# A change to a kernel

A Trainium2 kernel in raw Bass. Each change is traced through the code before it is run; then its result is given, and at the end why.

## The inputs

From the reference program:

~~~python
kernel_name = 'mk_xattn_ffn_d2_seqx_r4_8e1316'
~~~

The reference program's inputs, by name, type and shape:

~~~text
x: float32 [16, 112, 256]
ctx_1024: float32 [16, 375, 256]
mask_1x1xSxS2_ff0: float32 [1, 1, 112, 375]
mask_BxS_bk1: bool [16, 112]
L0_xattn_wq: float32 [256, 256]
L0_xattn_wk: float32 [256, 256]
L0_xattn_wv: float32 [256, 256]
L0_xattn_wo: float32 [256, 256]
L0_ffn_wr: float32 [8, 256]
L0_ffn_w1: float32 [8, 256, 1024]
L0_ffn_b1: float32 [8, 1024]
L0_ffn_w2: float32 [8, 1024, 256]
L0_ffn_b2: float32 [8, 256]
L1_ffn_gate_w: float32 [256, 8]
L1_ffn_w1: float32 [8, 256, 1024]
L1_ffn_w2: float32 [8, 1024, 256]
L1_ffn_w3: float32 [8, 256, 1024]
~~~

## The kernel

This version passes the check below. Parts that the changes do not touch are left out, as marked.

~~~python
from contextlib import ExitStack
import concourse.bass as bass
from concourse import mybir
F32 = mybir.dt.float32
F32R = mybir.dt.float32r
I32 = mybir.dt.int32
U8 = mybir.dt.uint8
ALU = mybir.AluOpType
ACT = mybir.ActivationFunctionType
AX = mybir.AxisListType
B, S, D, KEYS = 16, 112, 256, 375
H, HD = 16, 16
E, F = 8, 1024
T = B * S
CAP = 560
ROWS = E * CAP
DUMP = ROWS
CAPX = T
ROWS2 = E * CAPX
RW, RW_ID = 268, 264
KC = 125
# ... lines 22 to 29 stand in the diff
        self.owner, self.value, self.needed = owner, None, False
class Engine:
    def __init__(self, sem):
        self.sem, self.queue, self.blocks, self.main = sem, [], [], None
    def __call__(self, fn, *waits):
        t = Token(self)
        for w in waits:
            if w is not None:
                w.needed = True
        self.queue.append((fn, [w for w in waits if w is not None], t))
# ... lines 40 to 43 left out
        self.queue = []
# ... lines 45 to 47 left out
        for _, _, t in (self.main or self.queue) + [i for q in self.blocks for i in q]:
# ... lines 49 to 80 left out
def build_kernel(nc, x, ctx_n, ctx_t, mask, bmask, wq, wk, wv, wo, wrt, w1, b1, w2, b2, gw, v1, v2, v3, const, out):
    top = ExitStack()
    with top:
        def sb(name, shape, dt=F32, at=top):
            return at.enter_context(nc.sbuf_tensor(name, shape, dt))
        names = iter(range(1000))
        def sem():
            return top.enter_context(nc.semaphore(f"sem{next(names)}"))
        def slot():
            return Slot(sem())
        PE, VE, SC, PO, SP = (Engine(sem()) for _ in range(5))
        ps = top.enter_context(nc.psum_tensor("ps", [128, 8, 512], F32))
        xg_d = nc.dram_tensor("xg_scratch", [ROWS, D], F32)
        y_d = nc.dram_tensor("y_scratch", [ROWS + 128, D], F32)
        xg2_d = nc.dram_tensor("xg2_scratch", [ROWS2 + 128, RW], F32)
        cst = sb("cst", [128, C_N])
        XF = sb("X", [128, B, D])
# ... lines 98 to 108 stand in the diff
        posc = sb("posc", [S, B])
        zero = sb("zero", [128, 1, RW])
        R = {n: sb("r_" + n, [S, B, E]) for n in ("a", "b", "s1", "s2", "m", "l2", "tot", "pfx", "pg", "d")}
        m1 = sb("m1", [S, B, 1])
        m2 = sb("m2", [S, B, 1])
        g1 = sb("g1", [S, B, 1])
        g2 = sb("g2", [S, B, 1])
        tq = sb("tq", [S, B, 1])
        d1 = sb("d1", [S, B], I32)
        d2 = sb("d2", [S, B], I32)
        toki = sb("toki", [S, B], I32)
        ident = cst[:, C_ID:C_ID + 128]
# ... lines 121 to 125 left out
        def copy(e, o, i):
            return e.activation(o, i, ACT.Copy) if isinstance(e, bass.BassScalarEngine) else e.tensor_copy(o, i)
        def halves(hi, lo, src, first, second, *waits):
            t = first(lambda e: copy(e, hi, src), *waits)
# ... lines 130 to 132 left out
        A = ExitStack()
        wst = sb("wst", [128, 3, 2, D], at=A)
        wqh, wql, wkh, wkl, wvh, wvl = (sb("w_" + n, [128, 2, D], F32R, at=A) for n in ("qh", "ql", "kh", "kl", "vh", "vl"))
        wos = sb("wos", [128, 4, D], at=A)
        negm = sb("negm", [S, KEYS], at=A)
        CT = sb("CT", [128, 3, 2, KP], at=A)
        CH = sb("CH", [128, 2, 2, KP], F32R, at=A)
        CL = sb("CL", [128, 2, 2, KP], F32R, at=A)
        XH = sb("XH", [128, 2, S], F32R, at=A)
        XL = sb("XL", [128, 2, S], F32R, at=A)
        QS = sb("QS", [128, 2 * S], at=A)
        QSH = sb("QSH", [128, 2 * S], F32R, at=A)
        QSL = sb("QSL", [128, 2 * S], F32R, at=A)
        QH = sb("QH", [128, 2, H, S], F32R, at=A)
        QL = sb("QL", [128, 2, H, S], F32R, at=A)
        KH = sb("KH", [128, 2, 2, KP], F32R, at=A)
        KL = sb("KL", [128, 2, 2, KP], F32R, at=A)
        VV = sb("VV", [KC, 2, 3, H, 32], at=A)
        NS = sb("NS", [S, 4, KEYS], at=A)
# ... lines 152 to 158 stand in the diff
        s_ct = [slot() for _ in range(3)]
        ct_free = [None] * 3
        def load_ct(b, *waits):
            return s_ct[b % 3](SP, lambda e: e.dma_start(
                CT[:, b % 3, :, 0:KEYS], ctx_t[b].rearrange("(k p) n -> p k n", p=128)), *waits)
        t_w = {}
        t_ct = {0: load_ct(0)}
        for i, (sl, n, src, hi, lo) in enumerate(((s_w, "q", wq, wqh, wql), (s_w2, "k", wk, wkh, wkl), (s_w3, "v", wv, wvh, wvl))):
            t = sl(SP, lambda e, i=i, src=src: e.dma_start(wst[:, i, :, :], src.rearrange("(k p) n -> p k n", p=128)))
            _, t_w[n] = halves(hi[:], lo[:], wst[:, i, :, :], SC, VE, t)
        t_mask = s_w4(SP, lambda e: e.dma_start(negm[:], mask))
        t_ct[1] = load_ct(1)
        t_ct[2] = load_ct(2)
        t_z = PO(lambda e: e.memset(wos[:], 0.0))
        t_wo = [s_wo[j](SP, lambda e, j=j: e.dma_start(
            wos[32 * j:32 * j + 16, :, :], wo.rearrange("(g j d) n -> j d g n", g=4, j=4)[j]), t_z)
            for j in range(4)]
        t_wr = s_w5(SP, lambda e: e.dma_start(wrs[:], wrt.rearrange("(k p) n -> p k n", p=128)))
        t_gw = s_w6(SP, lambda e: e.dma_start(gws[:], gw.rearrange("(k p) n -> p k n", p=128)))
# ... lines 178 to 184 stand in the diff
        t_tok = PO(lambda e: e.iota(toki[:], [[S, B]], base=0, channel_multiplier=1))
        t_tok = PO(lambda e: e.tensor_copy(XN[:, :, RW_ID].bitcast(I32), toki[:]), t_tok, t_pad)
        t_negm = VE(lambda e: e.tensor_scalar(negm[:], negm[:], -1.0, None, ALU.mult), t_mask)
        t_posc = VE(lambda e: e.tensor_scalar(posc[:], bms[:], -1.0, 1.0, ALU.mult, ALU.add), t_bm)
        t_posc = VE(lambda e: e.tensor_scalar(posc[:], posc[:], NEG_BIG, None, ALU.mult), t_posc)
        s_z = [slot() for _ in range(4)]
        zt = {}
        def clear(i, dst, wd, pitch, ex, *waits):
            v = dst.ap()[ex * pitch:(ex + 1) * pitch, :].rearrange("(p c) d -> p c d", p=S)
            zt[i] = s_z[i](SP, lambda e: e.dma_start(v, zero[0:S, :, 0:wd].broadcast_to([S, pitch // S, wd])),
                           zt.get(i), *waits)
# ... lines 196 to 202 stand in the diff
            a = VE(lambda e: e.bn_aggr(out=st2[:, i, :], in_=st6[:, i, :]), a, old)
            a = PO(lambda e: e.tensor_scalar(rs[:, i:i + 1], st2[:, i, 1:2], EPS, None, ALU.add), a, old)
            return i, PO(lambda e: e.tensor_tensor(rs[:, i:i + 1], rs[:, i:i + 1], epsm[:, 1:2], ALU.pow), a, t_eps)
        def ln_apply(b, i, ready):
            a = VE(lambda e: e.tensor_scalar(XN[:, b, 0:D], X[:, b, :], st2[:, i, 0:1], rs[:, i:i + 1],
# ... lines 208 to 222 stand in the diff
            for k in range(2):
# ... lines 224 to 234 stand in the diff
            i, bk, free = bank()
            for k in range(2):
                t = PE(lambda e, k=k: e.matmul(ps[0:S, bk, 0:E], XT[:, j, k, :], w[:, k, :], start=k == 0, stop=k == 1),
                       t_xt, free, t_wt)
            xt_free[j] = t
            t = VE(lambda e: e.tensor_copy(lg[:, b, :], ps[0:S, bk, 0:E]), t)
            give(i, t)
            return t
        def mm3(out_ap, pairs, *waits):
            steps = [(l[x_], r[y_]) for l, r in pairs for x_, y_ in ((0, 0), (0, 1), (1, 0))]
            for n, (l, r) in enumerate(steps):
                t = PE(lambda e, n=n, l=l, r=r: e.matmul(out_ap, l, r, start=n == 0, stop=n == len(steps) - 1), *waits)
            return t
        flat = lambda v: v.rearrange("p b e -> p (b e)")
        def route(b0, nb, layer, ready, result):
# ... lines 250 to 261 left out
            for src, mx, mxv, sel in ((L, M1, m1, r["s1"]), (r["l2"], M2, m2, r["s2"])):
                if sel is r["s2"]:
                    t = VE(lambda e: e.scalar_tensor_tensor(out=flat(r["l2"]), in0=flat(r["s1"]), scalar=-3.0e38,
                                                            in1=flat(L), op0=ALU.mult, op1=ALU.add), t)
                t = red(mx, src, ALU.max, t)
                yield
                t = tt(sel, src, bc(mxv), ALU.is_equal, t)
                t = tt(sel, sel, bce(C_RANK), ALU.mult, t)
                yield
                t = red(TQ, sel, ALU.max, t)
# ... lines 272 to 277 stand in the diff
            c = PE(lambda e: e.matmul(ps[0:S, bk, 256:256 + nb * E], cst[0:S, C_ONE:C_ONE + S], flat(r["m"]), start=True,
                                      stop=True), t_m, free)
            c = tot = VE(lambda e: e.tensor_copy(flat(r["tot"]), ps[0:S, bk, 256:256 + nb * E]), c)
            c = VE(lambda e: e.tensor_copy(flat(r["pg"]), ps[0:S, bk, 0:nb * E]), c)
            give(i, c)
            if layer == 0:
                t = tt(TQ, M2, M1, ALU.subtract, t_m)
                e1 = SC(lambda e: e.activation(G2, TQ, ACT.Exp), t)
                yield
# ... lines 287 to 290 left out
            else:
                for G, thr_t, base in ((G1, m1, L), (G2, m2, r["l2"])):
# ... lines 293 to 306 left out
                    x_ = SC(lambda e: e.activation(r["b"], r["b"], ACT.Exp), t)
# ... lines 308 to 351 left out
            dst, bound, wd, z = ((xg_d, ROWS, D, 0), (xg2_d, ROWS2, RW, 1))[layer]
# ... lines 353 to 360 left out
                    result["n"] += 1
        s_sc = [slot() for _ in range(8)]
        class Steps:
            def __init__(self):
                self.list = []
            def advance(self, n):
                for _ in range(n):
                    if self.list and next(self.list[0], "end") == "end":
                        self.list.pop(0)
# ... lines 370 to 443 stand in the diff
            b, h = divmod(n, H)
            u, g = b % 2, h // 8
            sdone[n] = mm3(ps[0:S, n % 3, 0:KP], [((QH[:, u, h, :], QL[:, u, h, :]), (KH[:, u, g, :], KL[:, u, g, :]))],
# ... lines 447 to 463 stand in the diff
            g = (n0 % H) // 4
            for c in range(3):
                for j in range(4):
                    n = n0 + j
# ... lines 468 to 552 stand in the diff
        NR, NSTG = 10, 4
        WG = sb("WG", [128, NSTG, 1024], at=G)
        WH = sb("WH", [128, NR, 1024], F32R, at=G)
        WL = sb("WL", [128, NR, 1024], F32R, at=G)
        B1 = sb("B1", [128, E, 8], at=G)
        B2 = sb("B2", [S, 2, D], at=G)
        F1 = ExitStack()
        bufs = {}
        def expert_buffers(n):
            at = ExitStack()
            bufs["XG"] = sb("XG" + n, [S, 2, 5, RW], at=at)
            bufs["XH"] = sb("XGH" + n, [128, 2, CAP], F32R, at=at)
            bufs["XL"] = sb("XGL" + n, [128, 2, CAP], F32R, at=at)
# ... lines 566 to 572 stand in the diff
            for k in range(2):
                chunks.append(w1[ex, k * 128:(k + 1) * 128, :])
            for k in range(2):
                chunks.append(w2[ex, k * 512:(k + 1) * 512, :].rearrange("(k p) f -> p k f", p=128))
        for ex in range(E):
            for v in (v1, v3):
                for k in range(2):
                    chunks.append(v[ex, k * 128:(k + 1) * 128, :])
            for k in range(2):
# ... lines 582 to 588 stand in the diff
                src = chunks[n]
                dst = WG[:, n % NSTG, :]
                if len(src.shape) == 3:
                    dst = dst.rearrange("p (k f) -> p k f", k=4)
                w = phase_a_end[:2] if n < NSTG else [split[n - NSTG]]
                loaded[n] = s_stg[n % NSTG](SP, lambda e: e.dma_start(dst, src), *w)
                return True
        def feed(limit):
            while load_chunk():
                pass
            for _ in range(limit):
# ... lines 600 to 602 left out
                free = used.get(n - NR)
                _, t = halves(WH[:, n % NR, :], WL[:, n % NR, :], WG[:, n % NSTG, :], SC, (PO if n % 4 == 3 else VE),
                              loaded[n], free, *(phase_a_end if n < NR else ()))
                split[n] = t
                load_chunk()
        s_b1, s_b2, s_xg = slot(), [slot(), slot()], [slot(), slot()]
        s_add = [slot() for _ in range(10)]
        s_yo = [slot() for _ in range(10)]
        def weight(c, lo, hi):
            return WH[:, c % NR, lo:hi], WL[:, c % NR, lo:hi]
        def experts(layer, ready, adds_after):
# ... lines 614 to 620 stand in the diff
            un, yn = 0, 0
            adds = list(adds_after)
            ytoks = []
            def load_x(ex):
                u = ex % 2
                t_xg[ex] = s_xg[u](SP, lambda e: e.dma_start(
                    XG[:, u, :, 0:wd], src.ap()[ex * pitch:ex * pitch + CAP, :].rearrange("(c p) d -> p c d", p=S)),
                    *(xg_free[u] or ()), *ready)
                if layer == 0:
                    t_b2[ex] = s_b2[u](SP, lambda e: e.dma_start(B2[:, u, :], b2[ex:ex + 1, :].broadcast_to([S, D])),
                                       b2_free[u], *ready)
            def transposes(ex):
                u = ex % 2
                t = None
                for c0 in (0, 2, 4):
                    nc_ = min(2, 5 - c0)
                    i, bk, free = bank()
# ... lines 638 to 644 left out
                    _, t2 = halves(XH_[:, :, o_], XL_[:, :, o_], v, SC, VE, t, xgt_free)
# ... lines 646 to 650 left out
            xt = transposes(0)
            for ex in range(E):
# ... lines 653 to 655 left out
                c0 = base + per * ex
                for f in range(8):
                    for hf in range(2):
# ... lines 659 to 679 left out
                        _, ht = halves(HH[:, f, cols], HL[:, f, cols], g, VE, VE, a, ht_free)
# ... lines 681 to 684 left out
                for k in range(per - 2):
                    used[c0 + k] = xgt_free
                if ex + 1 < E:
                    xt = transposes(ex + 1)
                for c in range(5):
                    bk = 4 + yn % 2
                    yn += 1
                    m = mm3(ps[0:S, bk, 0:D], [
# ... lines 693 to 699 stand in the diff
                                                                            ALU.add), m, t_b2[ex], y_free[yi])
                        ytoks.append(s_yo[n](SP, lambda e, ex=ex, c=c, yi=yi: e.dma_start(
                            y_d.ap()[ex * CAP + c * S:ex * CAP + (c + 1) * S, :], YY[:, yi, :]), v))
                    else:
                        v = VE(lambda e, c=c, bk=bk, u=u, ex=ex, yi=yi: e.tensor_scalar(
                            YY[:, yi, :], ps[0:S, bk, 0:D], XG[:, u, c, D + ex:D + ex + 1], None, ALU.mult), m, y_free[yi])
                        ytoks.append(s_add[n](PO, lambda e, c=c, u=u, yi=yi: e.indirect_dma_start(
                            out=out2, out_offset=bass.IndirectOffsetOnAxis(ap=XG[:, u, c, RW_ID:RW_ID + 1].bitcast(I32), axis=0),
# ... lines 708 to 715 left out
                if layer == 0:
                    b2_free[u] = v
                else:
                    adds = ytoks[-5:]
                    xg_free[u] = adds
            return ytoks[-10:]
        bx = expert_buffers("0")
        t_b1 = s_b1(SP, lambda e: e.dma_start(B1[:], b1), *phase_a_end)
        feed(NR)
# ... lines 725 to 818 stand in the diff
        cj = cst[:, C_J:C_J + NJ]
        cjb = cj.unsqueeze(2).broadcast_to([128, NJ, E])
        je = lambda v: v.unsqueeze(1).broadcast_to([128, NJ, E])
        t = VE(lambda e: e.tensor_tensor(ov["n"][0:1, :], R["pfx"][0:1, B - 1, :], R["tot"][0:1, B - 1, :], ALU.add),
               r1["last"], r1["tot"])
        i, bk, free = bank()
        t = PE(lambda e: e.matmul(ps[:, bk, 0:E], cst[0:1, C_ONE:C_ONE + 128], ov["n"][0:1, :], start=True, stop=True), t, free)
        t = VE(lambda e: e.tensor_copy(ov["n"][:], ps[:, bk, 0:E]), t)
# ... lines 827 to 830 left out
        t = VE(lambda e: e.tensor_copy(ov["end"][:], ov["nb"][:]), t)
        for ex in range(1, E):
# ... lines 833 to 837 left out
        t = VE(lambda e: e.tensor_reduce(ov["ex"][:].unsqueeze(2), ov["t"][:], AX.X, ALU.add), t)
        t = VE(lambda e: e.tensor_scalar(ov["ex"][:], ov["ex"][:], float(E - 1), 128.0, ALU.min, ALU.mult), t)
# ... lines 840 to 843 left out
        for dst, v in (("row", "b"), ("lim", "c")):
# ... lines 845 to 860 left out
        WA, WB = WG[:, 0:2, :], WG[:, 2:4, :]
        def rows(dst, src, idx, *waits):
            return lambda s: s(PO, lambda e: e.indirect_dma_start(
                out=dst, out_offset=None, in_=src, in_offset=bass.IndirectOffsetOnAxis(ap=idx, axis=0)), *waits)
# ... lines 865 to 867 left out
        def ov_x(j, *waits):
            return rows(XO, xg2_d.ap()[:, :], ov["rowi"][:, j:j + 1], t_ov, z_x2, *waits)(s_ov[3])
# ... lines 870 to 872 left out
        def ov_block(j, tw, tw2, tx, prev):
            a, m, y, sc = prev
            i, bk, free = bank()
# ... lines 876 to 896 left out
            sc = s_ov[4](PO, lambda e: e.indirect_dma_start(
# ... lines 898 to 905 left out
        for j in range(1, NJ):
            for q in (PE, SC, VE, PO):
                q.next_block()
            _, m, y, sc = prev
# ... lines 910 to 922 left out
        def _(e):
            SP.play(e)
        @block.gpsimd
        def _(e):
            PO.play(e, ov["flag"])
        @block.scalar
        def _(e):
            SC.play(e, ov["flag"])
        @block.vector
        def _(e):
            VE.play(e, ov["flag"])
        @block.tensor
        def _(e):
            PE.play(e, ov["flag"])
def constants():
    import numpy as np
    c = np.zeros((128, C_N), np.float32)
    p = np.arange(128)
# ... lines 941 to 949 stand in the diff
    c[:, C_CAP2:C_CAP2 + 8] = CAPX * np.arange(8)
    c[:, C_I:C_I + NI] = CAP + 128 * np.arange(NI)
    c[:, C_J:C_J + NJ] = np.arange(NJ)
    c[:, C_P] = p
    return c
def kernel(x, ctx_1024, mask_1x1xSxS2_ff0, mask_BxS_bk1, L0_xattn_wq, L0_xattn_wk, L0_xattn_wv, L0_xattn_wo,
           L0_ffn_wr, L0_ffn_w1, L0_ffn_b1, L0_ffn_w2, L0_ffn_b2, L1_ffn_gate_w, L1_ffn_w1, L1_ffn_w2, L1_ffn_w3):
    import numpy as np
# ... lines 958 to 977 left out
~~~

## The check

Each version is built for the chip and then run in the instruction-level simulator with its race detector on. The run must end, and the outputs must be finite and agree with the reference within bounds. A version can fail by a data race, a semaphore race, a deadlock, NaN or inf, wrong values, a read of memory that it has not written, or a refusal by the build. The simulator fills memory that was never written with NaN and refuses most reads of bytes that still belong to an earlier tile.

## Change 1, to the kernel above

~~~diff
--- before.py
+++ after.py
@@ -22,8 +22,8 @@
 KP = 376
 NEG_BIG = 1.0e9
 EPS = 1e-5
-C_ID, C_TRI, C_ONE, C_SH, C_HM, C_RANK, C_CAP, C_CAP2, C_I, C_J, C_P, C_N = \
-    0, 128, 240, 368, 496, 504, 512, 520, 528, 538, 558, 559
+C_ID, C_TRI, C_ONE, C_SH, C_HM, C_RANK, C_CAP, C_CAP2, C_I, C_J, C_P, C_G, C_N = \
+    0, 128, 240, 368, 496, 504, 512, 520, 528, 538, 558, 560, 564
 NI, NJ = 10, 20
 class Token:
     def __init__(self, owner):
@@ -98,11 +98,11 @@
         XNF = sb("XN", [128, B, RW])
         X, XN = XF[0:S], XNF[0:S]
         lg = sb("lg", [S, B, E])
-        st6 = sb("st6", [S, 4, 6])
-        st2 = sb("st2", [S, 4, 2])
-        rs = sb("rs", [S, 4])
+        st6 = sb("st6", [S, 8, 6])
+        st2 = sb("st2", [S, 8, 2])
+        rs = sb("rs", [S, 8])
         epsm = sb("epsm", [S, 2])
-        XT = sb("XT", [128, 2, 2, S])
+        XT = sb("XT", [128, 4, 2, S])
         wrs = sb("wrs", [128, 2, E])
         gws = sb("gws", [128, 2, E])
         bms = sb("bms", [S, B], U8)
@@ -152,7 +152,8 @@
         MN = sb("MN", [S, 4], at=A)
         PP = sb("PP", [S, 4, KEYS], at=A)
         PT = sb("PT", [KC, 8, 3 * S], at=A)
-        OT = sb("OT", [128, 4 * S], at=A)
+        SM = sb("SM", [S, 2, H], at=A)
+        RT = sb("RT", [H, 4, S], at=A)
         OR = sb("OR", [128, 4 * S], at=A)
         s_w, s_w2, s_w3, s_w4, s_w5, s_w6, s_w7 = (slot() for _ in range(7))
         s_wo = [slot() for _ in range(4)]
@@ -178,7 +179,7 @@
         t_bm = s_w7(SP, lambda e: e.dma_start(bms[:], bmask))
         t_eps = PO(lambda e: e.memset(epsm[:, 1:2], -0.5))
         t_cpad = PO(lambda e: e.memset(CT[:, :, :, KEYS:KP], 0.0))
-        t_ones = PO(lambda e: e.memset(VV[:, :, :, :, 16:32], 1.0))
+        t_ones = PO(lambda e: e.memset(VV[:, :, :, :, 16:32], 0.0))
         t_zero = PO(lambda e: e.memset(zero[:], 0.0))
         t_zero1 = PO(lambda e: e.memset(zero[:, :, RW_ID:RW_ID + 1], 1.0), t_zero)
         t_pad = PO(lambda e: e.memset(XN[:, :, RW_ID:RW], 0.0))
@@ -196,7 +197,7 @@
         ln_n = [0]
         ln_free = {}
         def ln_stats(b, ready):
-            i = ln_n[0] % 4
+            i = ln_n[0] % 8
             ln_n[0] += 1
             old = ln_free.get(i)
             a = VE(lambda e: e.bn_stats(out=st6[:, i, :], in_=X[:, b, :]), ready, old)
@@ -208,15 +209,13 @@
                                              ALU.subtract, ALU.mult), ready)
             ln_free[i] = a
             return a
-        misc = {"n": 0, 0: None, 1: None}
-        MB = (6, 7)
+        banks = [(6, None), (7, None)]
         def bank():
-            i = misc["n"] % 2
-            misc["n"] += 1
-            return i, MB[i], misc[i]
-        def give(i, t):
-            misc[i] = t
-        xt_free = [None, None]
+            bk, t = banks.pop(0)
+            return bk, bk, t
+        def give(bk, t):
+            banks.append((bk, t))
+        xt_free = [None] * 4
         xt_n = [0]
         def transposed(b, ready):
             i, bk, free = bank()
@@ -224,11 +223,11 @@
                 t = PE(lambda e, k=k: e.transpose(ps[:, bk, k * S:(k + 1) * S], XN[:, b, k * 128:(k + 1) * 128],
                                                   ident[0:S, 0:S]), ready, free, t_cst)
             return i, ps[:, bk, 0:2 * S].rearrange("p (k s) -> p k s", k=2), t
-        def x_transposed(b, ready):
-            j = xt_n[0] % 2
+        def x_transposed(b, ready, scale=1.0):
+            j = xt_n[0] % 4
             xt_n[0] += 1
             i, src, t = transposed(b, ready)
-            t = SC(lambda e: e.activation(XT[:, j, :, :], src, ACT.Copy), t, xt_free[j])
+            t = SC(lambda e: e.activation(XT[:, j, :, :], src, ACT.Copy, scale=scale), t, xt_free[j])
             give(i, t)
             return j, t
         def router(b, w, j, t_xt, t_wt):
@@ -272,6 +271,8 @@
                 t = tt(sel, sel, bc(tq), ALU.is_equal, t)
                 yield
             t_m = tt(r["m"], r["s1"], r["s2"], ALU.add, t)
+            while not banks:
+                yield
             i, bk, free = bank()
             c = PE(lambda e: e.matmul(ps[0:S, bk, 0:nb * E], cst[0:S, C_TRI:C_TRI + S], flat(r["m"]), start=True, stop=True),
                    t_m, free)
@@ -370,74 +371,78 @@
             def finish(self):
                 while self.list:
                     self.advance(1)
+        class Together(Steps):
+            def advance(self, n=1):
+                for _ in range(n):
+                    self.list = [g for g in self.list if next(g, "end") != "end"]
         ln = {}
+        prep = {}
+        qs_free, x_free, on_free, rt_free = [None], [None], [None], [None]
+        qz_free, kt_free, v_free, ch_free, sm_free = ([None] * 2 for _ in range(5))
         def ln1(b):
             i, t = ln_stats(b, t_x)
+            yield
             ln[b] = ln_apply(b, i, t)
-        ln1(0)
-        prep = {}
-        qs_free, x_free, o_free = [None], [None], [None]
-        qz_free, kt_free, v_free, ch_free = [None] * 2, [None] * 2, [None] * 2, [None] * 2
-        wr_x = {}
-        def prep_x(b):
+        def prepare(b):
             u = b % 2
             th = SC(lambda e: e.activation(CH[:, u, :, :], CT[:, b % 3, :, :], ACT.Copy), t_ct[b], t_cpad, ch_free[u])
+            yield
             tl = PO(lambda e: e.tensor_tensor(CL[:, u, :, :], CT[:, b % 3, :, :], CH[:, u, :, :], ALU.subtract),
                     th, ch_free[u])
-            prep[b, "c"] = tl
             if b + 3 < B:
                 t_ct[b + 3] = load_ct(b + 3, tl)
             i, src, t = transposed(b, ln[b])
+            yield
             h_ = SC(lambda e: e.activation(XH[:], src, ACT.Copy), t, x_free[0])
+            yield
             l_ = VE(lambda e: e.tensor_tensor(XL[:], src, XH[:], ALU.subtract), h_, x_free[0])
             give(i, l_)
-            prep[b, "x"] = l_
-        def prep_q(b):
+            yield
             i, bk, free = bank()
             for g in range(2):
                 m = mm3(ps[:, bk, g * S:(g + 1) * S],
                         [((wqh[:, k, g * 128:(g + 1) * 128], wql[:, k, g * 128:(g + 1) * 128]), (XH[:, k, :], XL[:, k, :]))
-                         for k in range(2)], prep[b, "x"], free, t_w["q"])
+                         for k in range(2)], l_, free, t_w["q"])
             x_free[0] = m
-            u = b % 2
-            q = SC(lambda e: e.activation(QS[:], ps[:, bk, 0:2 * S], ACT.Copy), m, qs_free[0])
+            yield
+            q = SC(lambda e, bk=bk: e.activation(QS[:], ps[:, bk, 0:2 * S], ACT.Copy), m, qs_free[0])
             give(i, q)
             h_ = PO(lambda e: e.tensor_copy(QSH[:], QS[:]), q)
             l_ = PO(lambda e: e.tensor_tensor(QSL[:], QS[:], QSH[:], ALU.subtract), h_)
-            for dst, src in ((QH, QSH), (QL, QSL)):
+            for dst, src_ in ((QH, QSH), (QL, QSL)):
                 for g in range(2):
-                    z = PO(lambda e, g=g, dst=dst, src=src: e.tensor_tensor(
+                    z = PO(lambda e, g=g, dst=dst, src_=src_: e.tensor_tensor(
                         dst[:, u, 8 * g:8 * g + 8, :],
-                        src[:, g * S:(g + 1) * S].bitcast(F32).unsqueeze(1).broadcast_to([128, 8, S]),
+                        src_[:, g * S:(g + 1) * S].bitcast(F32).unsqueeze(1).broadcast_to([128, 8, S]),
                         cst[:, C_HM:C_HM + 8].unsqueeze(2).broadcast_to([128, 8, S]), ALU.mult), l_, qz_free[u], t_cst)
             qs_free[0] = z
             prep[b, "q"] = z
-        def prep_k(b, g):
-            i, bk, free = bank()
-            u = b % 2
-            m = mm3(ps[:, bk, 0:KP],
-                    [((wkh[:, k, g * 128:(g + 1) * 128], wkl[:, k, g * 128:(g + 1) * 128]),
-                      (CH[:, u, k, :], CL[:, u, k, :])) for k in range(2)], free, t_w["k"], prep[b, "c"])
-            h_ = SC(lambda e: e.activation(KH[:, u, g, :], ps[:, bk, 0:KP], ACT.Copy), m, kt_free[u])
-            l_ = VE(lambda e: e.tensor_tensor(KL[:, u, g, :], ps[:, bk, 0:KP], KH[:, u, g, :], ALU.subtract),
-                    h_, kt_free[u])
-            give(i, l_)
-            prep[b, "k", g] = l_
-        def prep_v(b, cs):
-            i, bk, free = bank()
-            u = b % 2
-            for n, c in enumerate(cs):
-                m = mm3(ps[0:KC, bk, n * D:(n + 1) * D],
+            yield
+            for g in range(2):
+                i, bk, free = bank()
+                m = mm3(ps[:, bk, 0:KP],
+                        [((wkh[:, k, g * 128:(g + 1) * 128], wkl[:, k, g * 128:(g + 1) * 128]),
+                          (CH[:, u, k, :], CL[:, u, k, :])) for k in range(2)], free, t_w["k"], tl)
+                yield
+                h_ = SC(lambda e, g=g, bk=bk: e.activation(KH[:, u, g, :], ps[:, bk, 0:KP], ACT.Copy), m, kt_free[u])
+                yield
+                l_ = VE(lambda e, g=g, bk=bk: e.tensor_tensor(KL[:, u, g, :], ps[:, bk, 0:KP], KH[:, u, g, :],
+                                                              ALU.subtract), h_, kt_free[u])
+                give(i, l_)
+                prep[b, "k", g] = l_
+            yield
+            for c in range(3):
+                i, bk, free = bank()
+                m = mm3(ps[0:KC, bk, 0:D],
                         [((CH[:, u, k, c * KC:(c + 1) * KC], CL[:, u, k, c * KC:(c + 1) * KC]),
-                          (wvh[:, k, :], wvl[:, k, :])) for k in range(2)], free, t_w["v"], prep[b, "c"])
-            t = SC(lambda e: copy(
-                e, VV[:, b % 2, cs[0]:cs[0] + len(cs), :, 0:HD],
-                ps[0:KC, bk, 0:len(cs) * D].rearrange("p (c h d) -> p c h d", c=len(cs), h=H)),
-                m, v_free[b % 2], t_ones)
-            give(i, t)
-            prep[b, "v", cs[0]] = t
-            if cs[0] == 2:
-                ch_free[u] = m
+                          (wvh[:, k, :], wvl[:, k, :])) for k in range(2)], free, t_w["v"], tl)
+                yield
+                t = SC(lambda e, c=c, bk=bk: e.activation(
+                    VV[:, u, c, :, 0:HD], ps[0:KC, bk, 0:D].rearrange("p (h d) -> p h d", h=H), ACT.Copy),
+                    m, v_free[u], t_ones)
+                give(i, t)
+            ch_free[u] = m
+            prep[b, "v"] = t
         sdone, rdone, edone, tdone, cdone, pvdone = {}, {}, {}, {}, {}, {}
         ofree = [None]
         def head_s(n):
@@ -447,17 +452,22 @@
                            prep[b, "q"], prep[b, "k", g], rdone.get(n - 3))
             if h == H - 1:
                 qz_free[u] = kt_free[u] = sdone[n]
+        def head_min(n):
             rdone[n] = VE(lambda e: e.tensor_tensor_reduce(
                 out=NS[:, n % 4, :], in0=ps[0:S, n % 3, 0:KEYS], in1=negm[:], scale=1.0, scalar=3.0e38,
                 op0=ALU.add, op1=ALU.min, accum_out=MN[:, n % 4:n % 4 + 1]), sdone[n], edone.get(n - 4), t_negm)
-            edone[n] = SC(lambda e: e.activation(PP[:, n % 4, :], NS[:, n % 4, :], ACT.Exp,
-                                                 bias=MN[:, n % 4:n % 4 + 1], scale=-1.0), rdone[n], tdone.get(n - 4))
+        def head_exp(n):
+            u, h = n // H % 2, n % H
+            edone[n] = SC(lambda e: e.activation(PP[:, n % 4, :], NS[:, n % 4, :], ACT.Exp, bias=MN[:, n % 4:n % 4 + 1],
+                                                 scale=-1.0, accum_out=SM[:, u, h:h + 1]), rdone[n], tdone.get(n - 4),
+                          sm_free[u])
         def head_t(n):
             for c in range(3):
                 tdone[n] = PE(lambda e, c=c: e.transpose(ps[0:KC, 3 + n % 2, c * S:(c + 1) * S],
                                                          PP[:, n % 4, c * KC:(c + 1) * KC], ident[0:S, 0:S]),
                               edone[n], cdone.get(n - 2))
-            cdone[n] = (SC if n % 8 in (1, 3, 6) else VE)(
+        def head_copy(n):
+            cdone[n] = (VE if n % 4 == 1 else SC)(
                 lambda e: copy(e, PT[:, n % 8, :], ps[0:KC, 3 + n % 2, 0:3 * S]), tdone[n], pvdone.get(n - 8))
         def head_pv(n0):
             b = n0 // H
@@ -468,85 +478,84 @@
                     t = PE(lambda e, c=c, j=j, n=n: e.matmul(
                         ps[32 * j:32 * j + 32, 5, g * S:(g + 1) * S], VV[:, b % 2, c, n % H, :],
                         PT[:, n % 8, c * S:(c + 1) * S], start=c == 0, stop=c == 2),
-                        cdone[n], ofree[0], prep[b, "v", 0], prep[b, "v", 2])
+                        *(cdone[n0 + j] for j in range(4)), ofree[0], prep[b, "v"])
             for j in range(4):
                 pvdone[n0 + j] = t
             if g == 3:
                 v_free[b % 2] = t
         fin = {}
-        ot_free = [None]
-        on_free = [None]
-        st = {}
-        def post1(b):
-            ofree[0] = st["ot"] = SC(lambda e: e.activation(OT[:], ps[:, 5, 0:4 * S], ACT.Copy), pvdone[b * H + 15], ot_free[0])
-        def post2(b):
+        def finish(b):
+            u = b % 2
+            r = VE(lambda e: e.reciprocal(SM[:, u, :], SM[:, u, :]), edone[b * H + 15])
+            yield
             i, bk, free = bank()
-            m = PE(lambda e: e.matmul(ps[:, bk, 0:4 * S], cst[:, C_SH:C_SH + 128], OT[:], start=True, stop=True),
-                   st["ot"], free)
-            r = VE(lambda e: e.reciprocal(OR[:], ps[:, bk, 0:4 * S]), m, on_free[0])
+            t = PE(lambda e, bk=bk: e.transpose(ps[0:H, bk, 0:S], SM[:, u, :], ident[0:S, 0:S]), r, free)
+            sm_free[u] = t
+            yield
+            r = VE(lambda e, bk=bk: e.tensor_tensor(
+                RT[:], ps[0:H, bk, 0:S].unsqueeze(1).broadcast_to([H, 4, S]),
+                cst[0:H, C_G:C_G + 4].unsqueeze(2).broadcast_to([H, 4, S]), ALU.mult), t, rt_free[0])
             give(i, r)
-            ot_free[0] = st["or"] = PO(lambda e: e.tensor_tensor(OR[:], OR[:], OT[:], ALU.mult), r)
-        def post3(b):
-            i, bk2, free = bank()
+            yield
+            i, bk, free = bank()
+            m = PE(lambda e, bk=bk: e.matmul(ps[:, bk, 0:4 * S], cst[0:H, C_SH:C_SH + 128],
+                                             RT[:].rearrange("h g s -> h (g s)"), start=True, stop=True), r, free)
+            rt_free[0] = m
+            yield
+            r = SC(lambda e, bk=bk: e.activation(OR[:], ps[:, bk, 0:4 * S], ACT.Copy), m, on_free[0])
+            give(i, r)
+            while b * H + 15 not in pvdone:
+                yield
+            r = VE(lambda e: e.tensor_tensor(OR[:], ps[:, 5, 0:4 * S], OR[:], ALU.mult), r, pvdone[b * H + 15])
+            ofree[0] = r
+            yield
+            i, bk, free = bank()
             for g in range(4):
-                m = PE(lambda e, g=g: e.matmul(ps[0:S, bk2, 0:D], OR[:, g * S:(g + 1) * S], wos[:, g, :],
-                                               start=g == 0, stop=g == 3), st["or"], free, *t_wo)
+                m = PE(lambda e, g=g, bk=bk: e.matmul(ps[0:S, bk, 0:D], OR[:, g * S:(g + 1) * S], wos[:, g, :],
+                                                      start=g == 0, stop=g == 3), r, free, *t_wo)
             on_free[0] = m
-            a = VE(lambda e: e.tensor_tensor(X[:, b, :], ps[0:S, bk2, 0:D], X[:, b, :], ALU.add), m)
+            yield
+            a = VE(lambda e, bk=bk: e.tensor_tensor(X[:, b, :], ps[0:S, bk, 0:D], X[:, b, :], ALU.add), m)
             give(i, a)
-            st["ln"] = ln_stats(b, a)
-        def post4(b):
-            i, t = st["ln"]
-            st["a"] = ln_apply(b, i, t)
-        def post5(b):
-            st["xt"] = x_transposed(b, st["a"])
-        def post6(b):
-            j, t = st["xt"]
+            i, t = ln_stats(b, a)
+            yield
+            t = ln_apply(b, i, t)
+            yield
+            j, t = x_transposed(b, t)
+            yield
             fin[b] = router(b, wrs, j, t, t_wr)
-        tasks = [prep_x, prep_q, lambda b: prep_k(b, 0), lambda b: prep_k(b, 1),
-                 lambda b: prep_v(b, [0, 1]), lambda b: prep_v(b, [2])]
-        for f in tasks:
-            f(0)
-        ln1(1)
+            if b in CHUNKS:
+                steps.list.append(route(*CHUNKS[b], 0, fin[b], r0))
+        steps, work = Steps(), Together()
+        r0 = {"sc": [], "n": 0}
+        CHUNKS = {3: (0, 4), 7: (4, 4), 11: (8, 4), 13: (12, 2), 15: (14, 2)}
+        work.list = [ln1(0)]
+        work.finish()
+        work.list = [prepare(0), ln1(1)]
+        work.finish()
         for ex in range(E):
             clear(0, xg_d, D, CAP, ex, t_zero)
         z_y = s_z[2](SP, lambda e: e.dma_start(y_d.ap()[ROWS:ROWS + 128, :], zero[:, 0, 0:D]), t_zero)
         z_x2 = s_z[3](SP, lambda e: e.dma_start(xg2_d.ap()[ROWS2:ROWS2 + 128, :], zero[:, 0, :]), t_zero1)
         N = B * H
-        later = {}
-        steps = Steps()
-        r0 = {"sc": [], "n": 0}
-        CHUNKS = {3: (0, 4), 7: (4, 4), 11: (8, 4), 13: (12, 2), 15: (14, 2)}
-        def chunk(c, layer, ready, res):
-            steps.list.append(route(*c, layer, ready, res))
-        for n in range(N + 24):
+        for n in range(N + 9):
             b, h = divmod(n, H)
-            if n < N:
-                head_s(n)
-                if h == 1 and b + 2 < B:
-                    ln1(b + 2)
-                if h == 8 and b < E:
-                    clear(1, xg2_d, RW, CAPX, b, t_zero1)
-                if h in (3, 6, 8, 10, 12, 14) and b + 1 < B:
-                    tasks[(3, 6, 8, 10, 12, 14).index(h)](b + 1)
-            if 0 <= n - 2 < N:
-                head_t(n - 2)
-            if n >= 7 and (n - 7) % 4 == 0 and n - 7 < N:
-                head_pv(n - 7)
-                if (n - 7) % H == 12:
-                    bb = (n - 7) // H
-                    for d, f in ((0, post1), (2, post2), (4, post3), (6, post4), (8, post5), (10, post6)):
-                        later.setdefault(n + d, []).append((f, bb))
-            for f, bb in later.pop(n, []):
-                f(bb)
-                if f is post6 and bb in CHUNKS:
-                    chunk(CHUNKS[bb], 0, fin[bb], r0)
+            if h == 0 and b + 2 < B:
+                work.list.append(ln1(b + 2))
+            if h == 0 and b + 1 < B:
+                work.list.append(prepare(b + 1))
+            if h == 2 and 0 < b <= B:
+                work.list.append(finish(b - 1))
+            if h == 8 and b < E:
+                clear(1, xg2_d, RW, CAPX, b, t_zero1)
+            for f, lag in ((head_t, 3), (head_s, 0), (head_copy, 4), (head_min, 1), (head_exp, 2)):
+                if 0 <= n - lag < N:
+                    f(n - lag)
+            if n >= 8 and n % 4 == 0 and n - 8 < N:
+                head_pv(n - 8)
+            work.advance()
             steps.advance(1)
-        for n in sorted(later):
-            for f, bb in later[n]:
-                f(bb)
-                if f is post6 and bb in CHUNKS:
-                    chunk(CHUNKS[bb], 0, fin[bb], r0)
+        work.finish()
         steps.finish()
         A.close()
         G = ExitStack()
@@ -566,7 +575,7 @@
             bufs["HH"] = sb("HTH" + n, [128, 8, CAP], F32R, at=at)
             bufs["HL"] = sb("HTL" + n, [128, 8, CAP], F32R, at=at)
             bufs["GT"] = sb("GT" + n, [128, 3, 280], at=at)
-            bufs["YY"] = sb("YY" + n, [S, 5, D], at=at)
+            bufs["YY"] = sb("YY" + n, [S, 3, D], at=at)
             return at
         chunks = []
         for ex in range(E):
@@ -582,7 +591,7 @@
                 chunks.append(v2[ex, k * 512:(k + 1) * 512, :].rearrange("(k p) f -> p k f", p=128))
         s_stg = [slot() for _ in range(NSTG)]
         loaded, split, used = {}, {}, {}
-        phase_a_end = [fin[B - 1], pvdone[N - 1], st["or"]] + r0["sc"][-1:]
+        phase_a_end = [fin[B - 1], pvdone[N - 1], ofree[0]] + r0["sc"][-1:]
         def load_chunk():
             n = len(loaded)
             if n < len(chunks) and n < len(split) + NSTG:
@@ -614,7 +623,7 @@
             base, per = (0, 4) if layer == 0 else (4 * E, 6)
             src, pitch, wd = ((xg_d, CAP, D), (xg2_d, CAPX, RW))[layer]
             XG, XH_, XL_, HH, HL, GT, YY = (bufs[n] for n in ("XG", "XH", "XL", "HH", "HL", "GT", "YY"))
-            xg_free, b2_free, y_free = [None] * 2, [None] * 2, [None] * 5
+            xg_free, b2_free, y_free = [None] * 2, [None] * 2, [None] * 3
             hb, yb, gt_free = [None] * 4, [None] * 2, [None] * 3
             ht_free, xgt_free = None, None
             t_xg, t_b2 = {}, {}
@@ -693,7 +702,7 @@
                         ((HH[:, k, c * S:(c + 1) * S], HL[:, k, c * S:(c + 1) * S]),
                          weight(c0 + per - 2 + k // 4, (k % 4) * D, (k % 4 + 1) * D)) for k in range(8)],
                         ht, yb[bk - 4], split[c0 + per - 2], split[c0 + per - 1])
-                    yi = c
+                    yi = (5 * ex + c) % 3
                     n = (5 * ex + c) % 10
                     if layer == 0:
                         v = VE(lambda e, yi=yi, bk=bk, u=u: e.tensor_tensor(YY[:, yi, :], ps[0:S, bk, 0:D], B2[:, u, :],
@@ -725,94 +734,102 @@
         ydone = experts(0, r0["sc"][-8:], [])
         bx.close()
         Cx = ExitStack()
-        gth = sb("gth", [S, 6, D], at=Cx)
-        CT2 = sb("CT2", [128, 3, 2, KEYS], at=Cx)
+        NG = 8
+        gth = sb("gth", [S, NG, D], at=Cx)
+        CT2 = sb("CT2", [128, 4, 2, KEYS], at=Cx)
         CN = sb("CN", [KC, 4, 3, D], at=Cx)
-        NS2 = sb("NS2", [S, 3, KEYS], at=Cx)
+        NS2 = sb("NS2", [S, 2, KEYS], at=Cx)
         MN2 = sb("MN2", [S, 4], at=Cx)
         SM2 = sb("SM2", [S, 4], at=Cx)
         RC2 = sb("RC2", [S, 4], at=Cx)
-        PP2 = sb("PP2", [S, 3, KEYS], at=Cx)
-        PT2 = sb("PT2", [KC, 3, 3 * S], at=Cx)
+        PP2 = sb("PP2", [S, 2, KEYS], at=Cx)
+        PT2 = sb("PT2", [KC, 2, 3 * S], at=Cx)
         s_cn = [slot() for _ in range(4)]
-        s_c2 = [slot() for _ in range(3)]
-        s_ga = [slot() for _ in range(6)]
+        s_c2 = [slot() for _ in range(4)]
+        s_ga = [slot() for _ in range(NG)]
         s_o = [slot() for _ in range(4)]
         ffn0_end = ydone
-        cn_free, c2_free, ga_free = [None] * 4, [None] * 3, [None] * 6
+        cn_free, c2_free, ga_free = [None] * 4, [None] * 4, [None] * NG
         sfr, pfr, ofr = [None] * 2, [None] * 2, [None] * 2
-        nsf, ppf, ptf = [None] * 3, [None] * 3, [None] * 3
+        nsf, ppf, ptf = [None] * 2, [None] * 2, [None] * 2
         fin2, d_ = {}, {}
         outs = []
         out2 = out.rearrange("b s d -> (b s) d")
-        def c0(b):
+        def attend(b):
+            i2, i4 = b % 2, b % 4
+            qs = []
+            for k, d in enumerate((d1, d2)):
+                i = (2 * b + k) % NG
+                qs.append(s_ga[i](PO, lambda e, d=d, i=i: e.indirect_dma_start(
+                    out=gth[:, i, :], out_offset=None, in_=y_d.ap()[:, :],
+                    in_offset=bass.IndirectOffsetOnAxis(ap=d[:, b:b + 1], axis=0)), z_y, ga_free[i], *ffn0_end))
+            yield
+            t_c = s_c2[i4](SP, lambda e: e.dma_start(CT2[:, i4, :, :], ctx_t[b].rearrange("(k p) n -> p k n", p=128)),
+                           c2_free[i4], *ffn0_end)
+            yield
             t = None
-            d_[b, "cn"] = s_cn[b % 4](SP, lambda e: e.dma_start(CN[:, b % 4, :, :], ctx_n[b].rearrange("(c p) d -> p c d", p=KC)),
-                                      cn_free[b % 4], *ffn0_end)
-            d_[b, "ct"] = s_c2[b % 3](SP, lambda e: e.dma_start(CT2[:, b % 3, :, :], ctx_t[b].rearrange("(k p) n -> p k n", p=128)),
-                                      c2_free[b % 3], *ffn0_end)
-            for k, (d, g) in enumerate(((d1, g1), (d2, g2))):
-                i = (2 * b + k) % 6
-                q = s_ga[i](PO, lambda e, d=d, i=i: e.indirect_dma_start(
-                    out=gth[:, i, :], out_offset=None, in_=y_d.ap()[:, :],
-                    in_offset=bass.IndirectOffsetOnAxis(ap=d[:, b:b + 1], axis=0)), z_y, ga_free[i], *ffn0_end)
+            for k, g in enumerate((g1, g2)):
+                i = (2 * b + k) % NG
                 t = VE(lambda e, g=g, i=i: e.scalar_tensor_tensor(
-                    out=X[:, b, :], in0=gth[:, i, :], scalar=g[:, b, 0:1], in1=X[:, b, :], op0=ALU.mult, op1=ALU.add), q, t)
+                    out=X[:, b, :], in0=gth[:, i, :], scalar=g[:, b, 0:1], in1=X[:, b, :], op0=ALU.mult, op1=ALU.add), qs[k], t)
                 ga_free[i] = t
-            d_[b, "ln"] = ln_stats(b, t)
-        def c1(b):
-            d_[b, "xt"] = x_transposed(b, ln_apply(b, *d_[b, "ln"]))
-        def c2(b):
-            i3, i2 = b % 3, b % 2
-            j, t = d_[b, "xt"]
+            i, t = ln_stats(b, t)
+            yield
+            t = ln_apply(b, i, t)
+            yield
+            j, t = x_transposed(b, t, -0.0625)
+            yield
             for k in range(2):
-                m = PE(lambda e, k=k: e.matmul(ps[0:S, i2, 0:KEYS], XT[:, j, k, :], CT2[:, i3, k, :],
-                                               start=k == 0, stop=k == 1), t, sfr[i2], d_[b, "ct"])
-            xt_free[j] = c2_free[i3] = m
-            a = VE(lambda e: e.tensor_scalar(NS2[:, i3, :], ps[0:S, i2, 0:KEYS], -0.0625, posc[:, b:b + 1], ALU.mult, ALU.add),
-                   m, nsf[i3], t_posc)
+                m = PE(lambda e, k=k: e.matmul(ps[0:S, i2, 0:KEYS], XT[:, j, k, :], CT2[:, i4, k, :],
+                                               start=k == 0, stop=k == 1), t, sfr[i2], t_c)
+            xt_free[j] = c2_free[i4] = m
+            t_n = s_cn[i4](SP, lambda e: e.dma_start(CN[:, i4, :, :], ctx_n[b].rearrange("(c p) d -> p c d", p=KC)),
+                           cn_free[i4], *ffn0_end)
+            yield
+            a = VE(lambda e: e.tensor_scalar(NS2[:, i2, :], ps[0:S, i2, 0:KEYS], posc[:, b:b + 1], None, ALU.add),
+                   m, nsf[i2], t_posc)
             sfr[i2] = a
-            i4 = b % 4
-            r = VE(lambda e: e.tensor_reduce(MN2[:, i4:i4 + 1], NS2[:, i3, :], AX.X, ALU.min), a)
-            x_ = SC(lambda e: e.activation(PP2[:, i3, :], NS2[:, i3, :], ACT.Exp, bias=MN2[:, i4:i4 + 1], scale=-1.0,
-                                           accum_out=SM2[:, i4:i4 + 1]), r, ppf[i3])
-            nsf[i3] = x_
-            d_[b, "x"] = x_
-        def c3(b):
-            i3, i2, i4 = b % 3, b % 2, b % 4
-            d_[b, "rc"] = VE(lambda e: e.reciprocal(RC2[:, i4:i4 + 1], SM2[:, i4:i4 + 1]), d_[b, "x"])
+            r = VE(lambda e: e.tensor_reduce(MN2[:, i4:i4 + 1], NS2[:, i2, :], AX.X, ALU.min), a)
+            yield
+            x_ = SC(lambda e: e.activation(PP2[:, i2, :], NS2[:, i2, :], ACT.Exp, bias=MN2[:, i4:i4 + 1], scale=-1.0,
+                                           accum_out=SM2[:, i4:i4 + 1]), r, ppf[i2])
+            nsf[i2] = x_
+            yield
+            rc = VE(lambda e: e.reciprocal(RC2[:, i4:i4 + 1], SM2[:, i4:i4 + 1]), x_)
             for c in range(3):
-                t = PE(lambda e, c=c: e.transpose(ps[0:KC, 2 + i2, c * S:(c + 1) * S], PP2[:, i3, c * KC:(c + 1) * KC],
-                                                  ident[0:S, 0:S]), d_[b, "x"], pfr[i2])
-            ppf[i3] = t
-            d_[b, "cp"] = pfr[i2] = SC(lambda e: e.activation(PT2[:, i3, :], ps[0:KC, 2 + i2, 0:3 * S], ACT.Copy), t, ptf[i3])
-        def c4(b):
-            i3, i2, i4 = b % 3, b % 2, b % 4
+                t = PE(lambda e, c=c: e.transpose(ps[0:KC, 2 + i2, c * S:(c + 1) * S], PP2[:, i2, c * KC:(c + 1) * KC],
+                                                  ident[0:S, 0:S]), x_, pfr[i2])
+            ppf[i2] = t
+            cp = pfr[i2] = SC(lambda e: e.activation(PT2[:, i2, :], ps[0:KC, 2 + i2, 0:3 * S], ACT.Copy), t, ptf[i2])
+            yield
             for c in range(3):
-                m = PE(lambda e, c=c: e.matmul(ps[0:S, 4 + i2, 0:D], PT2[:, i3, c * S:(c + 1) * S], CN[:, i4, c, :],
-                                               start=c == 0, stop=c == 2), d_[b, "cp"], d_[b, "cn"], ofr[i2])
-            ptf[i3] = cn_free[i4] = m
+                m = PE(lambda e, c=c: e.matmul(ps[0:S, 4 + i2, 0:D], PT2[:, i2, c * S:(c + 1) * S], CN[:, i4, c, :],
+                                               start=c == 0, stop=c == 2), cp, t_n, ofr[i2])
+            ptf[i2] = cn_free[i4] = m
+            yield
             a = VE(lambda e: e.scalar_tensor_tensor(out=X[:, b, :], in0=ps[0:S, 4 + i2, 0:D], scalar=RC2[:, i4:i4 + 1],
-                                                    in1=X[:, b, :], op0=ALU.mult, op1=ALU.add), m, d_[b, "rc"])
+                                                    in1=X[:, b, :], op0=ALU.mult, op1=ALU.add), m, rc)
             ofr[i2] = a
-            d_[b, "ln2"] = ln_stats(b, a)
+            i, t = ln_stats(b, a)
             if b % 4 == 3:
                 outs.append(s_o[b // 4](SP, lambda e: e.dma_start(out[b - 3:b + 1].rearrange("b s d -> s b d"),
                                                                    X[:, b - 3:b + 1, :]), a))
-        def c5(b):
-            d_[b, "xt2"] = x_transposed(b, ln_apply(b, *d_[b, "ln2"]))
-        def c6(b):
-            j, t = d_[b, "xt2"]
-            fin2[b] = router(b, gws, j, t, t_gw)
+            yield
+            t = ln_apply(b, i, t)
+            yield
+            j2, t = x_transposed(b, t)
+            yield
+            fin2[b] = router(b, gws, j2, t, t_gw)
             if b in CHUNKS:
-                chunk(CHUNKS[b], 1, fin2[b], r1)
+                steps.list.append(route(*CHUNKS[b], 1, fin2[b], r1))
         r1 = {"sc": [], "n": 0}
-        st_ = [c0, c1, c2, c3, c4, c5, c6]
-        for n in range(B + 6):
-            for k in reversed(range(7)):
-                if 0 <= n - k < B:
-                    st_[k](n - k)
-            steps.advance(8)
+        for n in range(B):
+            work.list.append(attend(n))
+            work.advance()
+            steps.advance(6)
+        while work.list:
+            work.advance()
+            steps.advance(6)
         steps.finish()
         def ot(o, a, b, op, t):
             return VE(lambda e: e.tensor_tensor(o, a, b, op), t)
@@ -941,9 +958,9 @@
     c[:, C_ID:C_ID + 128] = np.eye(128)
     c[:, C_TRI:C_TRI + 112] = p[:, None] <= np.arange(112)[None, :]
     c[:, C_ONE:C_ONE + 128] = 1.0
-    up = (p % 32) >= 16
     m = np.arange(128)[None, :]
-    c[:, C_SH:C_SH + 128] = up[:, None] & ((m == p[:, None]) | (m == p[:, None] - 16))
+    c[:H, C_SH:C_SH + 128] = (m % 32 < 16) & (m // 32 == p[:H, None] % 4)
+    c[:H, C_G:C_G + 4] = p[:H, None] // 4 == np.arange(4)[None, :]
     c[:, C_HM:C_HM + 8] = -0.25 * ((p[:, None] // 16) == np.arange(8)[None, :])
     c[:, C_RANK:C_RANK + 8] = 8 - np.arange(8)
     c[:, C_CAP:C_CAP + 8] = CAP * np.arange(8)
~~~

### Trace

1. The hunks in order.
- Constants: C_G=560, C_N=564.
- Top buffers: st6, st2, rs get 8 slots; XT gets 4.
- Phase A buffers: OT removed, SM and RT added.
- VV columns 16:32 are cleared to 0.0 instead of 1.0; `ln_stats` goes mod 8.
- `bank()`/`give()` become a FIFO list over PSUM banks 6 and 7.
- `x_transposed` takes a scale and 4 XT slots; `route` waits on `while not banks`.
- Phase A becomes generators `ln1`, `prepare`, `finish` under `Together`; heads split into s/min/exp/t/copy/pv.
- `phase_a_end` uses `ofree[0]`; YY has 3 slots.
- Layer 1 attention becomes `attend` with rings of 2, 4 and 8.
- `constants()` rewrites C_SH and adds C_G.

2. Can `banks.pop(0)` meet an empty list? `prepare(b+1)` starts at h=0. Its calls run: cast, transpose (bank taken), XH, XL (given), Q matmul (taken), QS (given), K in two pairs, V in three takes. The code after its last yield is call 15, at h=14. It holds at most one bank across a yield. `finish(b-1)` starts at h=2 and holds one bank over calls 2-3, 4-5 and 6-7; calls 9 and 10 take and give at once while it holds none; it ends at h=11. So at most one prepare and one finish live together: two banks. `route` yields until a bank exists, and its printed take and give have no yield between. `attend` takes and gives inside one call. The list does not run dry in printed code. The remaining lines of `ov_block` and `transposes` are left out.

3. Late binding: functions are queued and played later. Does a lambda see a rebound `bk`, `src` or `j`? `prepare` binds `bk=bk` and renames the loop variable `src_`, so `src` keeps the transposed view. `mm3` takes its AP at call time. Each `finish` lambda that uses `bk` binds it. `attend` uses `j2` for the second transpose, so the score matmul keeps `j`. Closed.

4. Order of heads. At trip n: t(n-3), s(n), copy(n-4), min(n-1), exp(n-2).
- Trip 10: s(10) waits rdone[7], made at trip 8.
- min(9) writes NS slot 1 after edone[5], made at trip 7.
- exp(8) writes PP slot 0 after tdone[4], made at trip 7.
- t(7) writes bank 4 after cdone[5], made at trip 9.
- Trip 12: copy(8) writes PT slot 0 after pvdone[0], made at trip 8.
- pv(4) at trip 12 needs cdone[4..7]; copy(7) was at trip 11. Copies alternate between ScalarE and VectorE, and `*(cdone[n0 + j] for j in range(4))` covers both.
- Last: pv(252) at trip 260, copy(255) at trip 259, and the range reaches 264.
All waits name tokens already queued, so one global order satisfies every queue; no cycle.

5. Bank 5: does the next batch overwrite it before it is read? The last pv of batch b is at h=4 of the next block. `finish(b)` call 5 is at h=6, finds pvdone and sets `ofree[0] = r`. The next first pv is at h=8 and waits on it. VectorE reads only after `pvdone[b * H + 15]`. The four `start` flags fall in four different quadrants per column group, so clearing `has_written` disturbs only finished groups; the Trainium skill's PSUM page says bits are cleared, not data.

6. Are SM, RT and OR written before they are read, and safe to rewrite? Exp writes SM[:, u, h] for 16 heads; the reciprocal waits on head 15 at h=1, one trip before. The same page calls the ScalarE queue strict FIFO, so the earlier heads are done. Batch b+2 waits `sm_free[u]`, set at the transpose. RT waits `rt_free`; OR waits `on_free`. All 128 OR partitions come from the matmul.

7. Is the scaling right? RT[h,g,s] = recip[h,s]·(h//4==g). C_SH selects m//32 == h%4 with m%32<16. Output (m,g,s) gets head 4g+j, which matches pv's n0+j. Rows 16:32 become 0·0, against zero rows of `wos`. SM sums 375 keys, the row that P holds. C_SH spans 16 partitions and 128 columns; the output has 448 columns, inside a bank. The new VectorE operations each take at most one tensor input from PSUM, and their operands start at partition 0. Correct.

8. prepare's rings: CH/CL wait ch_free from the last V matmul; K/Q wait tokens from head 15 of batch b-2; V copies run from call 13, and v_free was set at h=4. `ln[b+1]` is finished by call 2 of `ln1`, one block ahead. CT reload waits `tl`, which waits on `th`. Closed.

9. attend's tight rings. Calls: gather 1, CT2 2, add 3, apply 4, XT 5, scores and CN 6, NS2 7, exp 8, PT2 9, pv 10, add 11, apply 12, XT 13, router 14.
- Context b+4 is at call 2 when b is at call 6: `c2_free` is set earlier in that same advance, as the list runs oldest first.
- CN of b+4 at call 6 meets b at call 10: the same order sets `cn_free` first.
- gth for b+4 at call 1 meets b at call 5; ga_free was set at call 3.
- NS2: b+2 at call 7, b at 9, read at 8. PP2: b+2 at 8, b read it at 9. PT2: b+2 at 9, b read it at 10.
- XT: two slots per trip, freed next trip, reused after two trips. LN statistics: at most four outstanding of eight.
- MN2 and SM2 (ring 4): the reduce of b+4 waits exp of b+2 through nsf, so exp b is done; exp of b+4 waits that reduce, behind the reciprocal of b on VectorE.
Closed by the list order and these tokens.

10. The score scale moves into XT: -0.0625 is a power of two, so NS2 = psum + posc gives the same numbers.

11. Freed memory: WG loads wait `fin[15]` and `pvdone[255]`. fin[15] hangs on the whole chain SM, RT, OR, wos, X, LN, router. Cx buffers start behind `ffn0_end`, through t_c or qs.

12. YY with 3 slots: write k waits the store of k-3, and semaphore n%10 is reused only after write k-7 waited on store k-10. This needs `y_free[yi]` to be set in lines 708-715, which are left out.

13. Space. Phase B printed: top about 47096, G 100608, expert buffers 61952; total 209656 against about 212,800. The version before was larger: top grows by about 1956 and YY shrinks by 2048. Cx is 41216, below the 61952 it replaces. Phase A is near 176 KB. Fits.

14. Weighing. No fault found. The riskiest new access is the CN/CT2 reload in the same advance that frees its slot, closed by `[g for g in self.list if next(g, "end") != "end"]` running the oldest first. What remains is the unprinted users of `bank()` and `y_free`. The forecast is a pass.

Verdict before the run: it passes the check (chance of passing: 85 in 100).

### Result

The version passed the check.

## Why change 1 passed

A near version failed with a data race:

~~~text
RaceCondition: Single-core race (core 0)
WRITE(CT2) without proper synchronization with prior op WRITE(CT2) that updates sem66 to 16, but this WRITE only waited on sem66 >= 0. Both are SDMA packets (numbered per (queue, engine) ring, over the whole run, in the order their producers registered them): prior is packets on HWDGE queue of SP (qSPDynamicHW) engines 0,1,2,3,4,5,6,7,8,9,10,11,12,13,14,15 (#148 on engine 0); current is packets on HWDGE queue of SP (qSPDynamicHW) engines 0,1,2,3,4,5,6,7,8,9,10,11,12,13,14,15 (#153 on engine 0): same ring (engine 0), but no packet from #148 up to (not including) #153 carries DMB or WB, and a bi [cut]
[cut]
~~~

From that version to this one (the hunks that bear on the fault; one other is left out):

~~~diff
--- before.py
+++ after.py
@@ -737,5 +737,5 @@
         NG = 8
         gth = sb("gth", [S, NG, D], at=Cx)
-        CT2 = sb("CT2", [128, 3, 2, KEYS], at=Cx)
+        CT2 = sb("CT2", [128, 4, 2, KEYS], at=Cx)
         CN = sb("CN", [KC, 4, 3, D], at=Cx)
         NS2 = sb("NS2", [S, 2, KEYS], at=Cx)
@@ -746,9 +746,9 @@
         PT2 = sb("PT2", [KC, 2, 3 * S], at=Cx)
         s_cn = [slot() for _ in range(4)]
-        s_c2 = [slot() for _ in range(3)]
+        s_c2 = [slot() for _ in range(4)]
         s_ga = [slot() for _ in range(NG)]
         s_o = [slot() for _ in range(4)]
         ffn0_end = ydone
-        cn_free, c2_free, ga_free = [None] * 4, [None] * 3, [None] * NG
+        cn_free, c2_free, ga_free = [None] * 4, [None] * 4, [None] * NG
         sfr, pfr, ofr = [None] * 2, [None] * 2, [None] * 2
         nsf, ppf, ptf = [None] * 2, [None] * 2, [None] * 2
@@ -757,5 +757,5 @@
         out2 = out.rearrange("b s d -> (b s) d")
         def attend(b):
-            i2, i3, i4 = b % 2, b % 3, b % 4
+            i2, i4 = b % 2, b % 4
             qs = []
             for k, d in enumerate((d1, d2)):
@@ -765,6 +765,6 @@
                     in_offset=bass.IndirectOffsetOnAxis(ap=d[:, b:b + 1], axis=0)), z_y, ga_free[i], *ffn0_end))
             yield
-            t_c = s_c2[i3](SP, lambda e: e.dma_start(CT2[:, i3, :, :], ctx_t[b].rearrange("(k p) n -> p k n", p=128)),
-                           c2_free[i3], *ffn0_end)
+            t_c = s_c2[i4](SP, lambda e: e.dma_start(CT2[:, i4, :, :], ctx_t[b].rearrange("(k p) n -> p k n", p=128)),
+                           c2_free[i4], *ffn0_end)
             yield
             t = None
@@ -777,13 +777,13 @@
             yield
             t = ln_apply(b, i, t)
+            yield
+            j, t = x_transposed(b, t, -0.0625)
+            yield
+            for k in range(2):
+                m = PE(lambda e, k=k: e.matmul(ps[0:S, i2, 0:KEYS], XT[:, j, k, :], CT2[:, i4, k, :],
+                                               start=k == 0, stop=k == 1), t, sfr[i2], t_c)
+            xt_free[j] = c2_free[i4] = m
             t_n = s_cn[i4](SP, lambda e: e.dma_start(CN[:, i4, :, :], ctx_n[b].rearrange("(c p) d -> p c d", p=KC)),
                            cn_free[i4], *ffn0_end)
-            yield
-            j, t = x_transposed(b, t, -0.0625)
-            yield
-            for k in range(2):
-                m = PE(lambda e, k=k: e.matmul(ps[0:S, i2, 0:KEYS], XT[:, j, k, :], CT2[:, i3, k, :],
-                                               start=k == 0, stop=k == 1), t, sfr[i2], t_c)
-            xt_free[j] = c2_free[i3] = m
             yield
             a = VE(lambda e: e.tensor_scalar(NS2[:, i2, :], ps[0:S, i2, 0:KEYS], posc[:, b:b + 1], None, ALU.add),
~~~

The place most easily broken is the reload of a ring slot in `attend`. The ring wait of the CT2 load is whatever token `c2_free[i4]` holds when the generator reaches that line, and `None` is dropped by `if w is not None`. Call k of batch b runs on trip b+k-1. The CT2 load is call 2 and its matmul is call 6, so batch b+4 loads on trip b+5, the trip of batch b's matmul. `self.list = [g for g in self.list if next(g, "end") != "end"]` steps the oldest first, so `xt_free[j] = c2_free[i4] = m` has run.

The near version had three slots: batch b+3 loaded on trip b+4, before batch b's matmul was traced, with `c2_free[i3]` still `None` for the first reload. The message agrees: the second WRITE(CT2) "only waited on sem66 >= 0"; sem66 is the semaphore that the earlier WRITE(CT2) raises, so it belongs to an `s_c2` slot. The rule, from the code and message and matched by the Trainium skill's DMA page, is that a shared queue does not order two DMAs that write the same bytes, as these CT2 loads on SP's queue do; a wait must.

CN had the same weakness: its load at call 4 put batch b+4 on trip b+7, before the read on trip b+9 (not run separately). At call 6 both fall on trip b+9. `j2` keeps the late-bound `j` of the score matmul.

On a chip. No chip run of this version is shown, and a pass in the simulator leaves that open.

The trace in hindsight. The forecast was right. Step 9 decided it, and step 14 named the right access and closing line. One wording in step 9 is false: XT takes "two slots per trip, freed next trip, reused after two trips". That holds only on trips 12 to 19; trips 4 to 11 and 20 to 27 take one, as call 5 runs on trips 4 to 19 and call 13 on trips 12 to 27. The conclusion stands, since each slot is freed one trip after it is taken. Step 4's "Copies alternate between ScalarE and VectorE" is also inexact: `(VE if n % 4 == 1 else SC)` gives VectorE one copy in four, and the four `cdone` waits cover both engines all the same. Step 3's binding of `j2` is a real closure. Step 12 rested on the left-out setting of `y_free`, and steps 2 and 13 partly on left-out users of banks and space; the pass settles those for the simulator.

To carry over. When code that takes its wait tokens at trace time is turned into interleaved generators, count for each ring slot the trip on which the reload is traced against the trip on which the last reader sets the free token, including the order within one trip.
